# A change to a kernel

A Trainium2 kernel in raw Bass. Each change is traced through the code before it is run; then its result is given, and at the end why.

## The inputs

From the reference program:

~~~python
kernel_name = 'mk_prb_d1_jaxref_r8_c2dca7'
_drawn_inputs = setup_inputs
def setup_inputs(seed: int=0):
    np.random.seed(seed)
    _w = jnp.asarray
    def _L0_attn_setup():
        import math
        import jax, jax.numpy as jnp
        import numpy as np
        B, S, D, H = (1, 256, 256, 16)
        HD = D // H
        SCALE = HD ** (-0.5)
        EPS = 1e-05
        def _layernorm(y, w, b):
            mu = jnp.mean(y, -1, keepdims=True)
            var = jnp.mean((y - mu) ** 2, -1, keepdims=True)
            return (y - mu) * jax.lax.rsqrt(var + EPS) * w + b
        key = jax.random.key(seed)
        ks = jax.random.split(key, 8)
        std = D ** (-0.5)
        return {'x': jax.random.normal(ks[0], (B, S, D), jnp.float32), 'wq': jax.random.normal(ks[1], (D, D), jnp.float32) * std, 'wk': jax.random.normal(ks[2], (D, D), jnp.float32) * std, 'wv': jax.random.normal(ks[3], (D, D), jnp.float32) * std, 'wg': jax.random.normal(ks[4], (D, D), jnp.float32) * std, 'wo': jax.random.normal(ks[5], (D, D), jnp.float32) * std, 'ln_w': jnp.ones((D,), jnp.float32), 'ln_b': jnp.zeros((D,), jnp.float32)}
    _L0_attn_in = _L0_attn_setup()
    def _L0_ffn_setup():
        import jax, jax.numpy as jnp
        import numpy as np
        B, S, H = (1, 64, 256)
        I = 192
        E = 32
        K = 4
        SCALE = 1.8
        key = jax.random.key(seed)
        ks = jax.random.split(key, 9)
        init = lambda k, shape: jax.random.normal(k, shape, jnp.float32) * (1.0 / np.sqrt(shape[-1]))
        return {'x': jax.random.normal(ks[0], (B, S, H), jnp.float32), 'router_w': init(ks[1], (E, H)), 'router_b': jnp.zeros((E,), jnp.float32), 'gate_w': init(ks[2], (E, I, H)), 'up_w': init(ks[3], (E, I, H)), 'down_w': init(ks[4], (E, H, I)), 'shared_gate_w': init(ks[5], (I, H)), 'shared_up_w': init(ks[6], (I, H)), 'shared_down_w': init(ks[7], (H, I))}
    _L0_ffn_in = _L0_ffn_setup()
    _d = {'L0_attn_x': _L0_attn_in['x'], 'L0_attn_wq': _L0_attn_in['wq'], 'L0_attn_wk': _L0_attn_in['wk'], 'L0_attn_wv': _L0_attn_in['wv'], 'L0_attn_wg': _L0_attn_in['wg'], 'L0_attn_wo': _L0_attn_in['wo'], 'L0_attn_ln_w': _L0_attn_in['ln_w'], 'L0_attn_ln_b': _L0_attn_in['ln_b'], 'L0_ffn_router_w': _L0_ffn_in['router_w'], 'L0_ffn_router_b': _L0_ffn_in['router_b'], 'L0_ffn_gate_w': _L0_ffn_in['gate_w'], 'L0_ffn_up_w': _L0_ffn_in['up_w'], 'L0_ffn_down_w': _L0_ffn_in['down_w'], 'L0_ffn_shared_gate_w': _L0_ffn_in['shared_gate_w'], 'L0_ffn_shared_up_w': _L0_ffn_in['shared_up_w'], 'L0_ffn_shared_down_w': _L0_ffn_in['shared_down_w']}
    _x0 = _d['L0_attn_x']
    _d['L0_attn_x'] = jax.random.normal(jax.random.fold_in(jax.random.key(seed), 1), (2, 512, 256), dtype=_x0.dtype)
    del _x0
    return _d
def setup_inputs(seed=0):
    import zlib
    import numpy as np
    out = dict(_drawn_inputs(seed))
    spreads = {'L0_attn_ln_w': (1.0, 0.2), 'L0_attn_ln_b': (0.0, 0.1), 'L0_ffn_router_b': (0.0, 0.1)}
    factors = {}
    for name, (base, spread) in spreads.items():
        noise = np.random.default_rng([zlib.crc32(name.encode()), seed]).standard_normal(out[name].shape)
        drawn = base * np.exp(spread * noise) if base else spread * noise
        out[name] = jnp.asarray(drawn.astype(out[name].dtype))
    for name, factor in factors.items():
        out[name] = (out[name] * factor).astype(out[name].dtype)
    return out
~~~

## The kernel

This version passes the check below. Parts that the changes do not touch are left out, as marked.

~~~python
from contextlib import ExitStack
import numpy as np
import concourse.bass as bass
from concourse import mybir
F32 = mybir.dt.float32
BF16 = mybir.dt.bfloat16
U32 = mybir.dt.uint32
I32 = mybir.dt.int32
ALU = mybir.AluOpType
ACT = mybir.ActivationFunctionType
AX_X = mybir.AxisListType.X
P = 128
BATCH, SEQ, D = 2, 512, 256
TOK = BATCH * SEQ
NT = TOK // P
CPB = SEQ // P
KT = D // P
H, HD = 16, 16
HG = P // HD
SCALE = HD ** -0.5
EPS = 1e-5
# ... lines 22 to 28 stand in the diff
XW = KT * MB + D
EW = XW + P
PAIRS = E // 2
PW = 2 * EW
EARLY = 9
BATCH_IN = 3
# ... lines 35 to 40 left out
MAX_O = (TOPK * (TOK - P) // SUB) // SUBS
NB = E + MAX_O
O_BASE = (6, 9, 12, 14)
# ... lines 44 to 53 stand in the diff
C_QD = C_BM + P
C_KD = C_QD + KT * P
C_GC = C_KD + H
C_PM = C_GC + KT
# ... lines 58 to 65 stand in the diff
def head_of_slot(s):
    r, g, par = s // 4, s // 2 % 2, s % 2
    return HG * g + 2 * r + par
def constants():
# ... lines 70 to 79 left out
    for par in range(2):
        c[:, C_PM + par] = i // HD % 2 == par
# ... lines 82 to 90 stand in the diff
    c[:, C_ED:C_ED + E] = E * P - P - P * e[None, :]
    dist = i[None, :] - i[:, None]
# ... lines 93 to 117 left out
def build(nc, x, consts, decay, w_router, w_qkvg, w_out, lnwb, rbias, w_exp, w_ovf2, w_shared, xn_rows, xnt_rows, y_rows, out):
    with ExitStack() as ctx:
        def sb(name, shape, dt=F32):
            return ctx.enter_context(nc.sbuf_tensor(name, shape, dt))
        def sem(name):
            return ctx.enter_context(nc.semaphore(name))
# ... lines 124 to 129 stand in the diff
            n = int(np.prod(shape)) * mybir.dt.size(dt) // 4
            ap = arena[:, used[0]:used[0] + n]
            used[0] += n
            assert used[0] <= arena.shape[1]
            if dt != F32:
                ap = ap.bitcast(dt)
            if len(shape) == 2:
                ap = ap.rearrange("p (a b) -> p a b", a=shape[0])
            return ap
        def pair_weights(p):
            return w_mem[:, p * PW:(p + 1) * PW]
        x_sb = sb("x_sb", [P, NT, D])
        cst = sb("cst", [P, C_END])
        rw = sb("rw", [P, NA])
        codes = sb("codes", [P, NB, 2], U32)
        eid_row = sb("eid_row", [1, P + 1], I32)
# ... lines 146 to 152 left out
        topf = early(NT, TOPK)
        ex = early(NT, TOPK)
        exs = early(NT)
# ... lines 156 to 161 stand in the diff
        over_i = early(E, dt=I32)
        nsub = early(E)
        ends = early(E)
        ones_e = early(E)
        base = early(E)
        shift = early(E)
        slot_k = early(NA)
        slot_i = early(NA, dt=U32)
        blk_i = early(NA, dt=U32)
        pos_i = early(NA, dt=U32)
        blk_f = early(NA)
        pos_f = early(NA)
        inv = early(2 * NB)
        unused = early(NB)
        code_f = early(NB)
        le = early(E)
        rounds_i = early(1, dt=I32)
        eid = early(1)
        qk = early(2, 4 * P)
        assert used[0] - 4 * P >= 3 * PW
# ... lines 182 to 188 stand in the diff
        qeo = early(2, 2 * KT * P)
        qd = early(2, KT * P)
        v = early(2, D)
# ... lines 192 to 198 stand in the diff
        ktok = early(D)
        state = early(KT * P)
        pmask = early(KT * P)
        ystats = early(6)
# ... lines 203 to 209 stand in the diff
        ytok = early(2, D)
        yn = early(2, D)
# ... lines 212 to 215 left out
        xg_mem = sb("xg_mem", [P, RING * D])
        xg = xg_mem[:, :].rearrange("p (a b) -> p a b", a=RING)
        pos_hot = xg_mem[:, :].bitcast(BF16).rearrange("p (a b) -> p a b", a=NA)
# ... lines 219 to 227 stand in the diff
        silA = h_mem[:, 0:2 * P].rearrange("p (a b) -> p a b", a=2)
# ... lines 229 to 242 left out
        back = w_early[:, 0:NA * D].rearrange("p (t k d) -> p t k d", t=NT, k=TOPK)
# ... lines 244 to 249 stand in the diff
        x_in = [sem(f"x_in{i}") for i in range(NT // 2)]
# ... lines 251 to 254 left out
        wvg_in = sem("wvg_in")
# ... lines 256 to 261 stand in the diff
        lg_ps = sem("lg_ps")
# ... lines 263 to 296 left out
        xn_out = sem("xn_out")
# ... lines 298 to 303 left out
        mask_sb = sem("mask_sb")
        rank_ps = sem("rank_ps")
        rank_sb = sem("rank_sb")
        hot_sb = sem("hot_sb")
# ... lines 308 to 311 left out
        eid_sb = sem("eid_sb")
        codes_in = sem("codes_in")
        pool_go = sem("pool_go")
        tok_in = [sem(f"tok_in{i}") for i in range(RING)]
# ... lines 316 to 352 left out
        def states_before(t):
            return sum(1 for u in range(t) if u % CPB < CPB - 1)
# ... lines 355 to 357 left out
        def landed_with(p):
            return p // BATCH_IN * BATCH_IN + BATCH_IN - 1 if p < EARLY else p
        def later_rounds(eng, body):
            eng.wait_ge(eid_sb, 1)
# ... lines 362 to 366 left out
        def x_done(k):
            kind, n = SEQ_X[k]
# ... lines 369 to 379 stand in the diff
            sp.dma_start(lnb[:, :], lnwb[1].partition_broadcast(P)).then_inc(w_in, 16)
            for half in range(2):
                s = slice(half * NT // 2, (half + 1) * NT // 2)
                sp.wait_ge(xn_done, (half + 1) * NT // 2)
                sp.dma_start(xn_rows.rearrange("(t p) d -> p t d", p=P)[:, s, :], xn[:, s, :]).then_inc(xn_out, 16)
            sp.wait_ge(xnT_sb, NT // 2)
            sp.dma_start(xnt_rows, xnT[:, :, :].rearrange("p g n -> p (g n)")).then_inc(xnt_out, 16)
            def pairs_in(p, n):
                sp.dma_start(w_mem[:, p * PW:(p + n) * PW], w_exp[:, p * PW:(p + n) * PW]).then_inc(we_in[p + n - 1], 16)
            def overflow_in(first, signal):
                for j in range(SUBS):
# ... lines 391 to 398 stand in the diff
            sp.wait_ge(kt_ps, states_before(NT))
            sp.wait_ge(xnt_out, 16)
            for p in range(EARLY, PAIRS):
                if p == EARLY + 3:
                    sp.wait_ge(res_sb, NT)
                sp.wait_ge(we_in[p - 2 if p > EARLY else p - 1], 16)
                pairs_in(p, 1)
            sp.wait_ge(we_in[PAIRS - 1], 16)
            sp.dma_start(ws_mem[:, :], w_shared).then_inc(ws_in, 16)
            for j in range(STATIC_O):
                need(sp, od_ps, j)
                overflow_in(SUBS * j, wo_in[j])
            sp.wait_ge(xt_ps, len(X_ORDER))
            sp.dma_start(xg_mem[:, :], xnt_rows).then_inc(xnt_in, 16)
            def later(q):
                sp.wait_ge(l_idx, q + 1)
                overflow_in(SUBS * STATIC_O + SUBS * q, l_w)
            later_rounds(sp, later)
            for w in range(YRING):
                sp.wait_ge(sent[w], 16 * SENT[w])
            sp.wait_ge(l_end, 1)
            y_v = y_rows.rearrange("(k t p) d -> t p k d", t=NT, p=P)
            for t in range(NT):
                sp.dma_start(back[:, t], y_v[t]).then_inc(back_in[t], 16)
            for t in TOTAL_ORDER:
                sp.wait_ge(tot_sb[t], sum(n == t for pair in DVE_PARTS for n, _, _ in pair) + (t in POOL_TILES))
                sp.dma_start(out_v[:, t, :], x_sb[:, t, :]).then_inc(out_done, 16)
            sp.wait_ge(out_done, 16 * NT)
        @block.scalar
        def _(act):
            act.dma_start(cst[:, :], consts).then_inc(c_in, 16)
# ... lines 430 to 432 left out
            act.dma_start(rb[:, :], rbias.partition_broadcast(P)).then_inc(r_in, 16)
# ... lines 434 to 440 stand in the diff
            def take_values_gate(t):
# ... lines 442 to 446 left out
            def take_transposed(t):
                act.wait_ge(trb_ps, t + 1)
                nc.scalar.copy(zT[:, :], ps_po[:, D:2 * D]).then_inc(trb_sb, 1)
            def take_outputs(t):
                act.wait_ge(y_ps, t + 1)
                nc.scalar.copy(yT[:, :], ps_y[:, 0:D]).then_inc(yt_sb, 1)
            def take_output_tokens(t):
                act.wait_ge(yt_ps, t + 1)
                nc.scalar.copy(ytok[:, t % 2, :], ps_y[:, D:2 * D]).then_inc(ytok_sb, 1)
# ... lines 456 to 484 left out
            def copies(s, half):
                for b, base in enumerate(O_BASE):
# ... lines 487 to 489 left out
                    for j in range(SUBS):
                        if when[j] == (s, half):
                            if b == 0 and j == 0:
                                act.wait_ge(eid_sb, 1)
# ... lines 494 to 517 left out
                    gate_overflow(osil_sb)
# ... lines 519 to 526 stand in the diff
                if t + 1 < NT:
# ... lines 528 to 539 stand in the diff
                if t == 0:
# ... lines 541 to 570 left out
        def _(pool):
            steps = [0]
            def step(ins):
                steps[0] += 1
                ins.then_inc(pool_seq, 1)
                pool.wait_ge(pool_seq, steps[0])
            def mask_queries(t):
# ... lines 578 to 581 left out
                for par in range(2):
                    nc.gpsimd.tensor_scalar(qeo[:, t % 2, par * KT * P:(par + 1) * KT * P], q,
                                            cst[:, C_PM + par:C_PM + par + 1], None, ALU.mult).then_inc(q_ready, 1)
                nc.gpsimd.tensor_tensor(qd[:, t % 2, :], q, cst[:, C_QD:C_QD + KT * P], ALU.mult).then_inc(q_ready, 1)
# ... lines 586 to 592 stand in the diff
                                        ).then_inc(nm_sb, 1)
            def gate_output(t):
# ... lines 595 to 597 left out
                step(nc.gpsimd.tensor_tensor(z1[:, :], yn[:, t % 2, :], lnw[:, :], ALU.mult))
                step(nc.gpsimd.tensor_tensor(z1[:, :], z1[:, :], lnb[:, :], ALU.add))
                pool.wait_ge(vg_sb, 2 * (t + 1))
                nc.gpsimd.tensor_tensor(z[:, t % 2, :], z1[:, :], gate[:, t % 3, :], ALU.mult).then_inc(z_sb, 1)
            def column(b):
                return b[1] if b[0] == "P" else E + b[1]
# ... lines 604 to 609 stand in the diff
                c = column(SEQ_X[k])
                nc.gpsimd.indirect_dma_start(
                    xg[:, k % RING, :], None, xn_rows, bass.IndirectOffsetOnAxis(ap=codes[:, c, 0:1], axis=0),
                ).then_inc(tok_in[k % RING], 16)
# ... lines 614 to 621 left out
            def spread_values(t):
# ... lines 623 to 625 left out
                for par in range(2):
                    nc.gpsimd.tensor_copy(
                        vz[:, t % 2, :].rearrange("p (h c) -> p h c", c=2 * CT)[:, :, par * 3 * HD:par * 3 * HD + HD],
# ... lines 629 to 639 stand in the diff
                if t + 1 < NT:
# ... lines 641 to 643 left out
                if t + 1 < NT:
# ... lines 645 to 652 stand in the diff
            for k in range(RING, RING + AHEAD):
                gather(k)
            for k in range(len(SEQ_X)):
                if k + RING + AHEAD < len(SEQ_X):
                    gather(k + RING + AHEAD)
# ... lines 658 to 671 left out
            for i, n in enumerate(POOL_TILES):
                pool.wait_ge(sadd_sb, n + 1)
                for k in range(TOPK):
                    pool.wait_ge(wtd_sb, TOPK * i + k + 1)
                    ins = nc.gpsimd.tensor_tensor(x_sb[:, n, :], x_sb[:, n, :], back[:, n, k, :], ALU.add)
                    if k < TOPK - 1:
                        step(ins)
                    else:
                        ins.then_inc(tot_sb[n], 1)
        @block.vector
        def _(dve):
            steps = [0]
            def step(ins):
# ... lines 685 to 710 stand in the diff
                return nc.vector.bn_stats(stats[:, t, :], x_sb[:, t, :])
            def aggregate(t):
                return nc.vector.bn_aggr(mv[:, t, :], stats[:, t, :])
# ... lines 714 to 735 stand in the diff
                dve.wait_ge(lg_ps, NT)
                dve.wait_ge(r_in, 32)
                ins = nc.vector.tensor_tensor(logits[:, :, :], ps_po[:, 0:NT * E].rearrange("p (t e) -> p t e", t=NT),
                                              rb[:, :].unsqueeze(1).broadcast_to([P, NT, E]), ALU.add)
                ins.then_inc(lg_sb, 1)
            def choose_experts():
                dve.wait_ge(lg_sb, 1)
                for t in range(NT):
                    last = nc.vector.max(top[:, t, :], logits[:, t, :])
                step(last)
                for t in range(NT):
                    last = nc.vector.max_index(topi[:, t, :], top[:, t, :], logits[:, t, :])
                step(last)
                nc.vector.tensor_tensor(ex[:, :, :], top[:, :, 0:TOPK], top[:, :, 0:1].broadcast_to([P, NT, TOPK]),
                                        ALU.subtract).then_inc(soft_in, 1)
                step(nc.vector.tensor_copy(topf[:, :, :], topi[:, :, 0:TOPK]))
# ... lines 752 to 760 stand in the diff
                step(nc.vector.reciprocal(exs[:, :], exs[:, :]))
                nc.vector.scalar_tensor_tensor(rw[:, :].rearrange("p (t k) -> p t k", k=TOPK), ex[:, :, :], RSCALE,
                                               exs[:, :].unsqueeze(2).broadcast_to([P, NT, TOPK]), ALU.mult, ALU.mult)
            def take_ranks():
                dve.wait_ge(rank_ps, 1)
                r = ps_qk[:, D:2 * D].rearrange("p (t e) -> p t e", t=NT)
                nc.vector.tensor_tensor(ranks[:, :, :], r, cst[:, C_EB:C_EB + E].unsqueeze(1).broadcast_to([P, NT, E]),
                                        ALU.add)
# ... lines 769 to 775 stand in the diff
                step(nc.vector.tensor_copy(nsub[:, :], over_i[:, :]))
                dve.wait_ge(pool_cst, 1)
                step(nc.vector.tensor_tensor_scan(ends[:, :], ones_e[:, :], nsub[:, :], 0.0, ALU.mult, ALU.add))
                step(nc.vector.tensor_tensor(base[:, :], ends[:, :], nsub[:, :], ALU.subtract))
                step(nc.vector.scalar_tensor_tensor(shift[:, :], base[:, :], float(SUB), cst[:, C_ED:C_ED + E],
                                                    ALU.mult, ALU.add))
                step(nc.vector.tensor_tensor(spill[:, :, :], spill[:, :, :],
                                             shift[:, :].unsqueeze(1).broadcast_to([P, NT, E]), ALU.mult))
                step(nc.vector.tensor_tensor(ranks[:, :, :], ranks[:, :, :], spill[:, :, :], ALU.add))
                step(nc.vector.tensor_tensor(
# ... lines 786 to 791 stand in the diff
                                             ALU.logical_shift_right))
# ... lines 793 to 808 stand in the diff
            def make_codes():
                dve.wait_ge(inv_sb, 1)
                nc.vector.tensor_scalar(unused[:, :], inv[:, 0:NB], 0.0, cst[:, C_FILL:C_FILL + 1],
                                        ALU.is_equal, ALU.mult)
                step(nc.vector.tensor_scalar(code_f[:, :], inv[:, 0:NB], float(P), float(-P), ALU.mult, ALU.add))
                step(nc.vector.tensor_tensor(code_f[:, :], code_f[:, :], unused[:, :], ALU.add))
                step(nc.vector.tensor_tensor(codes[:, 0:NB, 1], code_f[:, :], inv[:, NB:2 * NB], ALU.add))
                nc.vector.tensor_scalar(codes[:, 0:NB, 0], codes[:, 0:NB, 1], TOK - 1, None,
                                        ALU.bitwise_and).then_inc(codes_in, 1)
                step(nc.vector.tensor_scalar(rounds_i[0:1, :], ends[0:1, E - 1:E], float(STATIC_O * SUBS - SUBS + 1),
                                             float(-(STATIC_O * SUBS - SUBS + 1)), ALU.max, ALU.add))
                nc.vector.tensor_scalar(eid_row[:, P:P + 1], rounds_i[0:1, :], SUBS.bit_length() - 1, None,
                                        ALU.logical_shift_right)
                step(nc.vector.tensor_scalar(le[:, :], ends[:, :], cst[:, C_PI:C_PI + 1], None, ALU.is_le))
                step(nc.vector.reduce_sum(eid[:, :], le[:, :], AX_X))
                nc.vector.tensor_scalar(eid[:, :], eid[:, :], float(E - 1), None, ALU.min).then_inc(eid_in, 1)
            def take_block_experts():
                dve.wait_ge(eid_ps, 1)
                nc.vector.tensor_copy(eid_row[:, 0:P], ps_qk[0:1, 0:P]).then_inc(eid_sb, 1)
            def decay_scores(t, r):
# ... lines 829 to 836 stand in the diff
                dve.wait_ge(kt_ps, states_before(t) + 1)
                nc.vector.tensor_tensor(ktok[:, :].rearrange("p (h d) -> p h d", h=H),
                                        ps_po[:, 0:D].rearrange("p (h d) -> p h d", h=H),
                                        cst[:, C_KD:C_KD + H].unsqueeze(2).broadcast_to([P, H, HD]),
                                        ALU.mult).then_inc(kt_sb, 1)
            def update_state(t):
                dve.wait_ge(pr_ps, states_before(t) + 1)
                first = t % CPB == 0
                to = state if first else pmask
                ins = nc.vector.tensor_tensor(to[:, :].rearrange("p (g n) -> p g n", g=KT),
                                              ps_po[:, 0:KT * P].rearrange("p (g n) -> p g n", g=KT),
                                              cst[:, C_BM:C_BM + P].unsqueeze(1).broadcast_to([P, KT, P]), ALU.mult)
                if first:
                    ins.then_inc(st_sb, 1)
# ... lines 851 to 857 left out
            def add_residual(t):
                dve.wait_ge(o_ps, t + 1)
                nc.vector.tensor_tensor(x_sb[:, t, :], x_sb[:, t, :], ps_po[:, D:2 * D], ALU.add).then_inc(res_sb, 1)
            def output_moments(t):
# ... lines 862 to 865 left out
                nc.vector.tensor_scalar(yhalf[:, :], ymv[:, 1:2], EPS, -0.5, ALU.add, ALU.mult).then_inc(mo_sb, 1)
            def multiply_unit(n):
# ... lines 868 to 870 left out
                nc.vector.tensor_tensor(hA[:, n % 4, :], silA[:, n % 2, :], gu[:, P:2 * P], ALU.mult).then_inc(h_sb, 1)
                half = slice(0, I2) if n % 2 == 0 else slice(I2, P)
                nc.vector.tensor_tensor(hC[half, p % 2, :], silC[0:I2, n % 2, :], gu[0:I2, c], ALU.mult).then_inc(h_sb, 1)
# ... lines 874 to 877 left out
            def multiply_overflow(signal):
                nc.vector.tensor_tensor(hO[:, 0:P], silO[:, 0:P], ps_og[:, P:2 * P], ALU.mult).then_inc(signal, 1)
                nc.vector.tensor_tensor(hO[:, P:I], silO[:, P:I], ps_og[:, 2 * P:2 * P + I2], ALU.mult).then_inc(signal, 1)
# ... lines 881 to 905 left out
                    overflow_result(O_BASE.index(s - 2))
# ... lines 907 to 937 stand in the diff
                    add_residual(NT - 2)
                if s == 2:
                    add_residual(NT - 1)
# ... lines 941 to 955 left out
            def shared_hidden(i):
                dve.wait_ge(ssil_sb, 2 * (i + 1))
                need(dve, sdn_ps, 2 * (i - 1))
                nc.vector.tensor_tensor(hSA[:, i % 2, :], silSA, ps_sa[i % 2][:, 2 * P:4 * P], ALU.mult).then_inc(sh_sb, 1)
# ... lines 960 to 963 left out
            def add_shared(i):
                for j in range(2):
                    n = 2 * i + j
                    dve.wait_ge(sdn_ps, n + 1)
                    nc.vector.tensor_tensor(x_sb[:, n, :], x_sb[:, n, :], ps_dn[j][:, 0:D], ALU.add).then_inc(sadd_sb, 1)
# ... lines 969 to 972 left out
            for pair in DVE_PARTS:
# ... lines 974 to 976 left out
                for k in range(TOPK):
                    for n, lo, hi in pair:
# ... lines 979 to 981 left out
                        else:
                            dve.wait_ge(dve_step, done[n, lo])
                        a = n * TOPK + k
                        ins = nc.vector.scalar_tensor_tensor(x_sb[:, n, lo:hi], back[:, n, k, lo:hi], rw[:, a:a + 1],
                                                             x_sb[:, n, lo:hi], ALU.mult, ALU.add)
                        if k < TOPK - 1:
                            steps[0] += 1
                            done[n, lo] = steps[0]
                            ins.then_inc(dve_step, 1)
                        else:
                            ins.then_inc(tot_sb[n], 1)
        @block.tensor
        def _(pe):
            def warm_up(n):
                for _ in range(n):
                    nc.tensor.matmul(ps_y[:, :], ones_bf[:, :], ones_bf[:, :].unsqueeze(1).broadcast_to([P, 4, P]),
                                     start=True, stop=True)
            pe.wait_ge(ones_sb, 1)
            warm_up(WARM_UP)
# ... lines 1001 to 1018 stand in the diff
                last.then_inc(lg_ps, 1)
            def route_ranks():
                pe.wait_ge(pool_cst, 1)
                pe.wait_ge(mask_sb, 1)
                nc.tensor.matmul(ps_qk[:, D:2 * D], lt_bf[:, :], mask[:, :, :].rearrange("p t e -> p (t e)"),
                                 start=True, stop=False, skip_group_check=True)
                for t in range(NT - 1):
                    after = NT - 1 - t
                    nc.tensor.matmul(ps_qk[:, D + (t + 1) * E:2 * D].rearrange("p (t e) -> p t e", e=E), ones_bf[:, :],
                                     mask[:, t:t + 1, :].broadcast_to([P, after, E]),
                                     start=False, stop=True, skip_group_check=True)
                for t in range(NT):
                    last = nc.tensor.matmul(ps_qk[:, 0:E], ones_bf[:, :], mask[:, t, :],
                                            start=False, stop=(t == NT - 1), skip_group_check=True)
                last.then_inc(rank_ps, 1)
            def route_inverse():
                pe.wait_ge(hot_sb, 1)
                for a in range(NA):
                    last = nc.tensor.matmul(ps_qk[:, 0:2 * NB], pos_hot[:, a, :], blk_code[:, a, :],
                                            start=(a == 0), stop=(a == NA - 1))
# ... lines 1039 to 1055 stand in the diff
                last.then_inc(qk_ps, 1)
            def project_vg(t):
# ... lines 1058 to 1086 left out
            def route(t):
# ... lines 1088 to 1092 left out
                if t == T_EXPERT:
                    pe.wait_ge(eid_in, 1)
                    nc.tensor.matmul(ps_qk[0:1, 0:P], eid[:, :], ident[:, :], start=True, stop=True).then_inc(eid_ps, 1)
# ... lines 1096 to 1143 left out
            def transpose_pair(p):
                for j in range(2):
                    k = AT["P", 2 * p + j]
                    pe.wait_ge(tok_in[k % RING], 16 * (k // RING + 1))
# ... lines 1148 to 1224 left out
            def expert_step(s):
# ... lines 1226 to 1238 left out
                if s in O_BASE:
                    k = AT["O", O_BASE.index(s)]
                    pe.wait_ge(tok_in[k % RING], 16 * (k // RING + 1))
                    pe.wait_ge(res_sb, NT)
                    transpose_overflow(xg[:, k % RING, :]).then_inc(xt_ps, 1)
# ... lines 1244 to 1259 left out
            warm_up(WARM_UP // 4)
            pe.wait_ge(xnT_sb, 1)
            pe.wait_ge(wqk_in, 16)
# ... lines 1263 to 1277 stand in the diff
                    transpose_outputs(t - 1)
# ... lines 1279 to 1284 stand in the diff
                if more:
                    project_vg(t + 1)
# ... lines 1287 to 1292 stand in the diff
                weigh_values(t)
                if t % CPB < CPB - 1:
# ... lines 1295 to 1389 left out
    xn_rows = nc.dram_tensor("xn_rows", (TOK, D), F32, kind="Internal").ap()
# ... lines 1391 to 1395 left out
~~~

## The check

Each version is built for the chip and then run in the instruction-level simulator with its race detector on. The run must end, and the outputs must be finite and agree with the reference within bounds. A version can fail by a data race, a semaphore race, a deadlock, NaN or inf, wrong values, a read of memory that it has not written, or a refusal by the build. The simulator fills memory that was never written with NaN and refuses most reads of bytes that still belong to an earlier tile. The race detector takes semaphore waits and drains, with what follows from them, as order. Queue order serves between TensorE's matmuls and transposes, except in the row-tile case below; on another engine it does not order a compute instruction's write after an earlier compute instruction's read, whatever the distance. It also counts as data races, when nothing orders them, two engines on one PSUM bank and 32-partition quadrant, reads included; two matmuls from different row tiles of one tiling mode into one bank and quadrant; and two Pool instructions in which different Q7 cores both read or both write the same 16 partitions, the cores being counted from each operand's start partition. A wait on an engine's compute instruction covers its earlier compute instructions. Most reads of SBUF or PSUM bytes last written under another tensor's name are refused, padding included.

## Change 1, to the kernel above

~~~diff
--- before.py
+++ after.py
@@ -22,7 +22,6 @@
 E, TOPK, I = 32, 4, 192
 I2 = I - P
 RSCALE = 1.8
-RSQRT_MAGIC = 0x5F3759DF
 ROWS = TOK * TOPK
 NA = NT * TOPK
 MB = 3 * P
@@ -44,10 +43,10 @@
 RING = 8
 AHEAD = 4
 YRING = 4
-T_RANK, T_INVERT, T_EXPERT = 1, 4, 5
+T_RANK, T_INVERT, T_EXPERT = 1, 5, 6
 DVE_PARTS, POOL_TILES = (((1, 0, D), (2, 0, D)), ((4, 0, D), (5, 0, D)), ((7, 0, D // 2), (7, D // 2, D))), (0, 3, 6)
 TOTAL_ORDER = (1, 2, 0, 4, 5, 3, 6, 7)
-WARM_UP = 16
+WARM_UP = 20
 CT = 32
 C_ID = 0
 C_BM = C_ID + P
@@ -58,8 +57,7 @@
 C_IO = C_PM + 2
 C_PI = C_IO + P
 C_FILL = C_PI + 1
-C_TK = C_FILL + 1
-C_LT = C_TK + NA
+C_LT = C_FILL + 1
 C_EB = C_LT + P
 C_ED = C_EB + E
 C_END = C_ED + E
@@ -82,9 +80,6 @@
     c[:, C_IO:C_IO + P] = i[None, :]
     c[:, C_PI] = i
     c[:, C_FILL] = ROWS + P + i
-    for t in range(NT):
-        for k in range(TOPK):
-            c[:, C_TK + t * TOPK + k] = 1 + k * NT + t
     c[:, C_LT:C_LT + P] = i[:, None] < i[None, :]
     e = np.arange(E)
     c[:, C_EB:C_EB + E] = P * e[None, :]
@@ -124,6 +119,7 @@
         w_mem = sb("w_mem", [P, PAIRS * PW + SUBS * OW])
         w_early = w_mem[:, 0:EARLY * PW]
         arena = w_mem[:, EARLY * PW:PAIRS * PW + SUBS * OW]
+        xn = w_mem[:, (EARLY - BATCH_IN) * PW:(EARLY - BATCH_IN) * PW + NT * D].rearrange("p (t d) -> p t d", t=NT)
         o_mem = w_mem[:, PAIRS * PW:PAIRS * PW + SUBS * OW]
         used = [0]
         def early(*shape, dt=F32):
@@ -156,6 +152,7 @@
         chosen = early(NA, E, dt=BF16)
         mask = early(NT, E, dt=BF16)
         lt_bf = early(P, dt=BF16)
+        iota_bf = early(P, dt=BF16)
         ones_bf = early(P, dt=BF16)
         ranks = early(NT, E)
         spill = early(NT, E)
@@ -182,7 +179,6 @@
         vz = early(2, H * CT)
         dec = early(H * P)
         st = early(H * P)
-        xn = st.rearrange("p (t d) -> p t d", t=NT)
         wo = early(KT, D)
         lnw = early(D)
         lnb = early(D)
@@ -192,7 +188,7 @@
         stats = early(NT, 6)
         mv = early(NT, 2)
         rstd = early(NT)
-        var = early(NT)
+        var_eps = early(NT)
         newton = early(NT)
         half_v = early(NT)
         gate = early(3, D)
@@ -203,7 +199,7 @@
         yhalf = early(1)
         ynewton = early(1)
         yvar = early(1)
-        minus_half = early(1)
+        minus_half = early(NT)
         ymv = early(2)
         yrstd = early(2)
         shift_y = early(2)
@@ -219,9 +215,9 @@
         xb_mem = sb("xb_mem", [P, 5 * KT * P])
         xbT = xb_mem[:, 0:4 * KT * P].rearrange("p (a b) -> p a b", a=2)
         xbO = xb_mem[:, 4 * KT * P:5 * KT * P]
-        blk_hot = xb_mem[:, 0:NA * NB // 2].bitcast(BF16).rearrange("p (a b) -> p a b", a=NA)
         y_mem = sb("y_mem", [P, YRING * D])
         ysb = y_mem[:, :].rearrange("p (a b) -> p a b", a=YRING)
+        mask_half = y_mem[:, 0:NT * E].bitcast(BF16).rearrange("p (t k e) -> p t k e", t=NT, k=TOPK // 2)
         prod = y_mem[:, 0:NA * E].rearrange("p (a b) -> p a b", a=NA)
         h_mem = sb("h_mem", [P, 12 * P + 2 * I + 2 * P])
         blk_code = h_mem[:, 0:NA * NB].bitcast(BF16).rearrange("p (a b) -> p a b", a=NA)
@@ -244,6 +240,7 @@
         bank = [ctx.enter_context(nc.psum_tensor(f"bank{i}", [P, 512], F32)) for i in range(8)]
         ps_tr, ps_qk, ps_vg, ps_sg, ps_s0, ps_s1, ps_y, ps_po = bank
         ps_s = [ps_s0, ps_s1, ps_sg, ps_tr]
+        ps_f = [ps_s0, ps_y, ps_po, ps_y]
         ps_xt, ps_gu, ps_dn, ps_og, ps_ot = [ps_qk, ps_vg], [ps_s0, ps_s1], [ps_sg, ps_tr], ps_y, ps_po
         ps_sa, ps_sc = ps_xt, ps_gu
         ident = cst[:, C_ID:C_ID + P]
@@ -256,6 +253,8 @@
         d_in = sem("d_in")
         dve_step = sem("dve_step")
         pool_seq = sem("pool_seq")
+        mom_sb = sem("mom_sb")
+        pow_sb = sem("pow_sb")
         xn_done = sem("xn_done")
         xnT_ps = sem("xnT_ps")
         xnT_sb = sem("xnT_sb")
@@ -369,11 +368,14 @@
             return X_AT[kind, n - n % 2 if kind == "P" else n] + 1
         @block.sync
         def _(sp):
-            for u in range(NT // 2):
+            def tokens_in(u):
                 s = slice(2 * u, 2 * u + 2)
                 sp.dma_start(x_sb[:, s, :], x_v[:, s, :]).then_inc(x_in[u], 16)
+            tokens_in(0)
             sp.dma_start(wqkvg[:, :, 0:2 * D], w_qkvg[:, :, 0:2 * D]).then_inc(wqk_in, 16)
             sp.dma_start(wqkvg[:, :, 2 * D:4 * D], w_qkvg[:, :, 2 * D:4 * D]).then_inc(wvg_in, 16)
+            for u in range(1, NT // 2):
+                tokens_in(u)
             sp.dma_start(dec[:, :], decay).then_inc(d_in, 16)
             sp.dma_start(wo[:, :, :], w_out).then_inc(w_in, 16)
             sp.dma_start(lnw[:, :], lnwb[0].partition_broadcast(P)).then_inc(w_in, 16)
@@ -391,8 +393,10 @@
                     e = sp.value_load(eid_row[0:1, bass.ds(first + j, 1)], min_val=0, max_val=E - 1)
                     sp.dma_start(o_mem[I2:P, j * OW + XW:(j + 1) * OW], w_ovf2[bass.ds(e * I2, I2), :]).then_inc(signal, 16)
             for p in range(0, EARLY, BATCH_IN):
+                if p + BATCH_IN == EARLY:
+                    sp.wait_ge(xnT_ps, NT // 2)
+                    sp.wait_ge(xn_out, 32)
                 pairs_in(p, BATCH_IN)
-            sp.wait_ge(xn_out, 32)
             sp.wait_ge(eid_sb, 1)
             sp.wait_ge(qk_ps, NT)
             sp.wait_ge(vg_ps, NT)
@@ -434,7 +438,7 @@
             def take_features(u):
                 act.wait_ge(xnT_ps, u + 1)
                 nc.scalar.copy(xnT[:, :, 2 * u * P:2 * (u + 1) * P],
-                               ps_s[u % 2][:, :].rearrange("p (g n) -> p g n", g=KT)).then_inc(xnT_sb, 1)
+                               ps_f[u][:, :].rearrange("p (g n) -> p g n", g=KT)).then_inc(xnT_sb, 1)
             def take_queries_keys(t):
                 act.wait_ge(qk_ps, t + 1)
                 nc.scalar.copy(qk[:, t % 2, :], ps_qk[:, :]).then_inc(qk_sb, 1)
@@ -519,8 +523,6 @@
             take_features(0)
             take_queries_keys(0)
             take_values_gate(0)
-            for u in range(1, NT // 2):
-                take_features(u)
             for t in range(NT):
                 if t >= 1:
                     take_output_tokens(t - 1)
@@ -528,12 +530,17 @@
                     take_queries_keys(t + 1)
                 else:
                     take_pair_tokens(0)
+                if t == 0:
+                    take_features(1)
+                    take_features(2)
                 if t >= 2:
                     take_transposed(t - 2)
                 if t + 1 < NT:
                     take_values_gate(t + 1)
                 else:
                     take_pair_tokens(1)
+                if t == 0:
+                    take_features(3)
                 if t >= 1:
                     normalise_output(t - 1)
                 take_outputs(t)
@@ -586,7 +593,7 @@
             def output_scale(t):
                 s = slice(t % 2, t % 2 + 1)
                 pool.wait_ge(mo_sb, t + 1)
-                step(nc.gpsimd.tensor_tensor(yrstd[:, s], yvar[:, :], minus_half[:, :], ALU.pow))
+                step(nc.gpsimd.tensor_tensor(yrstd[:, s], yvar[:, :], minus_half[:, 0:1], ALU.pow))
                 step(nc.gpsimd.tensor_scalar(ynewton[:, :], yrstd[:, s], yrstd[:, s], yhalf[:, :], ALU.mult, ALU.mult))
                 step(nc.gpsimd.tensor_scalar(yrstd[:, s], ynewton[:, :], 1.5, yrstd[:, s], ALU.add, ALU.mult))
                 nc.gpsimd.tensor_scalar(shift_y[:, s], yrstd[:, s], ymv[:, 0:1], -1.0, ALU.mult, ALU.mult
@@ -604,6 +611,7 @@
             def gather(k):
                 if k == 0:
                     pool.wait_ge(codes_in, 1)
+                    pool.wait_ge(xn_out, 32)
                 if k >= RING:
                     pool.wait_ge(xt_ps, x_done(k - RING))
                 pool.sem_inc(pool_go, 1)
@@ -629,11 +637,17 @@
                         v[:, t % 2, :].rearrange("p (h d) -> p h d", d=2 * HD)[:, :, par * HD:(par + 1) * HD]
                     ).then_inc(vz_sb, 1)
             nc.gpsimd.memset(ones_bf[:, :], 1.0).then_inc(ones_sb, 1)
+            step(nc.gpsimd.memset(minus_half[:, :], -0.5))
+            def token_scale(i, s):
+                pool.wait_ge(mom_sb, i + 1)
+                nc.gpsimd.tensor_tensor(rstd[:, s], var_eps[:, s], minus_half[:, s], ALU.pow).then_inc(pow_sb, 1)
+            token_scale(0, slice(0, 2))
+            nc.gpsimd.memset(ones_e[:, :], 1.0)
+            step(nc.gpsimd.memset(vz[:, :, :], 0.0))
+            token_scale(1, slice(2, NT))
             pool.wait_ge(c_in, 16)
-            nc.gpsimd.memset(ones_e[:, :], 1.0)
-            nc.gpsimd.memset(minus_half[:, :], -0.5)
+            nc.gpsimd.tensor_copy(iota_bf[:, :], cst[:, C_IO:C_IO + P])
             nc.gpsimd.tensor_copy(lt_bf[:, :], cst[:, C_LT:C_LT + P]).then_inc(pool_cst, 1)
-            step(nc.gpsimd.memset(vz[:, :, :], 0.0))
             mask_queries(0)
             spread_values(0)
             for t in range(NT):
@@ -645,8 +659,8 @@
                     spread_values(t + 1)
                 if t >= 1:
                     gate_output(t - 1)
-                if t >= T_EXPERT:
-                    for k in range(3 * (t - T_EXPERT), min(3 * (t - T_EXPERT) + 3, RING)):
+                if t >= T_INVERT:
+                    for k in range(3 * (t - T_INVERT), min(3 * (t - T_INVERT) + 3, RING)):
                         gather(k)
             output_scale(NT - 1)
             gate_output(NT - 1)
@@ -685,26 +699,12 @@
                 steps[0] += 1
                 ins.then_inc(dve_step, 1)
                 dve.wait_ge(dve_step, steps[0])
-            def inverse_sqrt(y, variance, v, a, h, between=()):
-                fill = iter(between)
-                def link(ins):
-                    steps[0] += 1
-                    ins.then_inc(dve_step, 1)
-                    next(fill, lambda: None)()
-                    dve.wait_ge(dve_step, steps[0])
-                nc.vector.tensor_scalar(h, variance, EPS, -0.5, ALU.add, ALU.mult)
-                link(nc.vector.tensor_scalar(v, variance, EPS, None, ALU.add))
-                link(nc.vector.tensor_scalar(a.bitcast(I32), v.bitcast(I32), 1, None, ALU.logical_shift_right))
-                link(nc.vector.tensor_scalar(y.bitcast(I32), a.bitcast(I32), -1, RSQRT_MAGIC, ALU.mult, ALU.add))
-                for _ in range(3):
-                    if y.shape[-1] == 1:
-                        link(nc.vector.scalar_tensor_tensor(a, y, y, h, ALU.mult, ALU.mult))
-                    else:
-                        link(nc.vector.tensor_tensor(a, y, y, ALU.mult))
-                        link(nc.vector.tensor_tensor(a, a, h, ALU.mult))
-                    link(nc.vector.scalar_tensor_tensor(y, a, 1.5, y, ALU.add, ALU.mult))
-                for f in fill:
-                    f()
+            def refine(i, s):
+                y, a, h = rstd[:, s], newton[:, s], half_v[:, s]
+                dve.wait_ge(pow_sb, i + 1)
+                step(nc.vector.tensor_tensor(a, y, y, ALU.mult))
+                step(nc.vector.tensor_tensor(a, a, h, ALU.mult))
+                step(nc.vector.scalar_tensor_tensor(y, a, 1.5, y, ALU.add, ALU.mult))
             def moments(t):
                 if t % 2 == 0:
                     dve.wait_ge(x_in[t // 2], 16)
@@ -714,22 +714,25 @@
             def normalise(t):
                 nc.vector.tensor_scalar(xn[:, t, :], x_sb[:, t, :], mv[:, t, 0:1], rstd[:, t:t + 1],
                                         ALU.subtract, ALU.mult).then_inc(xn_done, 1)
-            dve.wait_ge(x_in[0], 16)
+            def scale_moments(s):
+                nc.vector.tensor_scalar(var_eps[:, s], mv[:, s, 1], EPS, None, ALU.add)
+                nc.vector.tensor_scalar(half_v[:, s], mv[:, s, 1], EPS, -0.5, ALU.add, ALU.mult).then_inc(mom_sb, 1)
             moments(0)
             step(moments(1))
             aggregate(0)
             step(aggregate(1))
-            inverse_sqrt(rstd[:, 0:2], mv[:, 0:2, 1], var[:, 0:2], newton[:, 0:2], half_v[:, 0:2],
-                         [lambda: None] * 4 + [lambda: moments(2), lambda: moments(3)])
+            scale_moments(slice(0, 2))
+            refine(0, slice(0, 2))
             normalise(0)
             normalise(1)
-            for t in range(4, NT):
+            for t in range(2, NT):
                 last = moments(t)
             step(last)
             for t in range(2, NT):
                 last = aggregate(t)
             step(last)
-            inverse_sqrt(rstd[:, 2:NT], mv[:, 2:NT, 1], var[:, 2:NT], newton[:, 2:NT], half_v[:, 2:NT])
+            scale_moments(slice(2, NT))
+            refine(1, slice(2, NT))
             for t in range(2, NT):
                 normalise(t)
             def take_logits():
@@ -752,9 +755,9 @@
                 step(nc.vector.tensor_tensor(
                     chosen[:, :, :], cst[:, C_IO:C_IO + E].unsqueeze(1).broadcast_to([P, NA, E]),
                     topf[:, :, :].rearrange("p t k -> p (t k)").unsqueeze(2).broadcast_to([P, NA, E]), ALU.is_equal))
-                with nc.allow_low_precision(reason="the sums are 0 or 1"):
-                    nc.vector.tensor_reduce(mask[:, :, :], chosen[:, :, :].rearrange("p (t k) e -> p t e k", k=TOPK),
-                                            AX_X, ALU.add).then_inc(mask_sb, 1)
+                by_k = chosen[:, :, :].rearrange("p (t k) e -> p t k e", k=TOPK)
+                step(nc.vector.tensor_tensor(mask_half[:, :, :, :], by_k[:, :, 0:2], by_k[:, :, 2:4], ALU.add))
+                nc.vector.tensor_tensor(mask[:, :, :], mask_half[:, :, 0], mask_half[:, :, 1], ALU.add).then_inc(mask_sb, 1)
             def weigh_choices():
                 dve.wait_ge(soft_ex, 1)
                 step(nc.vector.reduce_sum(exs[:, :], ex[:, :, :], AX_X))
@@ -769,7 +772,7 @@
                 nc.vector.tensor_scalar(spill[:, :, :], r, float(P), None, ALU.is_ge)
                 nc.vector.tensor_scalar(over_i[:, :], ps_qk[:, 0:E], float(P), float(SUB - 1 - P), ALU.max, ALU.add
                                         ).then_inc(rank_sb, 1)
-            def assign_slots():
+            def rank_slots():
                 dve.wait_ge(rank_sb, 1)
                 step(nc.vector.tensor_scalar(over_i[:, :], over_i[:, :], SUB.bit_length() - 1, None,
                                              ALU.logical_shift_right))
@@ -786,6 +789,7 @@
                     prod[:, :, :].rearrange("p (t k) e -> p t k e", k=TOPK),
                     chosen[:, :, :].rearrange("p (t k) e -> p t k e", k=TOPK),
                     ranks[:, :, :].unsqueeze(2).broadcast_to([P, NT, TOPK, E]), ALU.mult))
+            def assign_slots():
                 step(nc.vector.reduce_sum(slot_k[:, :], prod[:, :, :], AX_X))
                 step(nc.vector.tensor_copy(slot_i[:, :], slot_k[:, :]))
                 step(nc.vector.tensor_scalar(blk_i[:, :], slot_i[:, :], P.bit_length() - 1, None,
@@ -793,16 +797,18 @@
                 step(nc.vector.tensor_scalar(pos_i[:, :], slot_i[:, :], P - 1, None, ALU.bitwise_and))
                 nc.vector.tensor_copy(blk_f[:, :], blk_i[:, :])
                 step(nc.vector.tensor_copy(pos_f[:, :], pos_i[:, :]))
-            def one_hot_positions():
-                nc.vector.tensor_tensor(pos_hot[:, :, :], cst[:, C_IO:C_IO + P].unsqueeze(1).broadcast_to([P, NA, P]),
-                                        pos_f[:, :].unsqueeze(2).broadcast_to([P, NA, P]), ALU.is_equal)
-            def one_hot_blocks():
-                step(nc.vector.tensor_tensor(blk_hot[:, :, :], cst[:, C_IO:C_IO + NB].unsqueeze(1).broadcast_to([P, NA, NB]),
-                                             blk_f[:, :].unsqueeze(2).broadcast_to([P, NA, NB]), ALU.is_equal))
-                nc.vector.tensor_tensor(blk_code[:, :, 0:NB], blk_hot[:, :, :],
-                                        cst[:, C_TK:C_TK + NA].unsqueeze(2).broadcast_to([P, NA, NB]), ALU.mult)
-                nc.vector.tensor_scalar(blk_code[:, :, NB:2 * NB], blk_hot[:, :, :], cst[:, C_PI:C_PI + 1], None,
-                                        ALU.mult).then_inc(hot_sb, 1)
+            def one_hot_positions(part):
+                for a in range(part * NA // 2, (part + 1) * NA // 2):
+                    nc.vector.tensor_scalar(pos_hot[:, a, :], iota_bf[:, :], pos_f[:, a:a + 1], None, ALU.is_equal)
+            def code_blocks():
+                for a in range(NA):
+                    code = float(1 + a % TOPK * NT + a // TOPK)
+                    last = nc.vector.tensor_scalar(blk_code[:, a, 0:NB], iota_bf[:, 0:NB], blk_f[:, a:a + 1], code,
+                                                   ALU.is_equal, ALU.mult)
+                step(last)
+            def code_rows():
+                nc.vector.tensor_scalar(blk_code[:, :, NB:2 * NB], blk_code[:, :, 0:NB], 0.0, cst[:, C_PI:C_PI + 1],
+                                        ALU.is_gt, ALU.mult).then_inc(hot_sb, 1)
             def take_inverse():
                 dve.wait_ge(inv_ps, 1)
                 nc.vector.tensor_copy(inv[:, :], ps_qk[:, 0:2 * NB]).then_inc(inv_sb, 1)
@@ -829,8 +835,6 @@
                 dve.wait_ge(sc_ps, 4 * t + r + 1)
                 if t == 0 and r == 0:
                     dve.wait_ge(d_in, 16)
-                    dve.wait_ge(xn_out, 32)
-                    dve.wait_ge(xnT_ps, NT // 2)
                 nc.vector.tensor_tensor(st[:, 4 * r * P:4 * (r + 1) * P], ps_s[r][:, :],
                                         dec[:, 4 * r * P:4 * (r + 1) * P], ALU.mult).then_inc(sc_sb, 1)
             def decay_keys(t):
@@ -907,31 +911,37 @@
             for t in range(NT):
                 for r in range(HG // 2):
                     decay_scores(t, r)
-                if t == 0:
-                    take_logits()
                 if t % CPB > 0:
                     update_state(t - 1)
                 if t >= 1:
                     output_moments(t - 1)
+                if t == T_RANK + 1:
+                    rank_slots()
+                if t == T_RANK + 2:
+                    assign_slots()
+                    one_hot_positions(0)
+                if t == T_RANK + 3:
+                    one_hot_positions(1)
+                    code_blocks()
+                if t == T_INVERT:
+                    code_rows()
+                if t >= 2:
+                    add_residual(t - 2)
+                if t == 0:
+                    take_logits()
+                if t % CPB < CPB - 1:
+                    decay_keys(t)
+                if t == 0:
+                    choose_experts()
                 if t == T_RANK:
                     take_ranks()
-                    assign_slots()
                 if t == T_RANK + 1:
                     weigh_choices()
-                    one_hot_positions()
-                if t == T_RANK + 2:
-                    one_hot_blocks()
                 if t == T_INVERT:
                     take_inverse()
                     make_codes()
                 if t == T_EXPERT:
                     take_block_experts()
-                if t >= 2:
-                    add_residual(t - 2)
-                if t % CPB < CPB - 1:
-                    decay_keys(t)
-                if t == 0:
-                    choose_experts()
             def finish_attention(s):
                 if s == 0:
                     output_moments(NT - 1)
@@ -1001,18 +1011,17 @@
             pe.wait_ge(c_in, 16)
             def transpose_tokens(u):
                 pe.wait_ge(xn_done, 2 * u + 2)
-                if u >= 2:
-                    pe.wait_ge(xnT_sb, u - 1)
+                if u == 3:
+                    pe.wait_ge(xnT_sb, 2)
                 for g in range(KT):
                     for j in range(2):
                         o = (2 * g + j) * P
-                        last = nc.tensor.transpose(ps_s[u % 2][:, o:o + P], xn[:, 2 * u + j, g * P:(g + 1) * P], ident)
+                        last = nc.tensor.transpose(ps_f[u][:, o:o + P], xn[:, 2 * u + j, g * P:(g + 1) * P], ident)
                 last.then_inc(xnT_ps, 1)
             def router_logits(t):
                 if t == 0:
                     pe.wait_ge(r_in, 32)
-                if t % 2 == 0:
-                    pe.wait_ge(xnT_sb, t // 2 + 1)
+                    pe.wait_ge(xnT_sb, NT // 2)
                 for g in range(KT):
                     last = nc.tensor.matmul(ps_po[:, t * E:(t + 1) * E], xnT[:, g, t * P:(t + 1) * P], wr[:, g, :],
                                             start=(g == 0), stop=(g == KT - 1))
@@ -1039,17 +1048,14 @@
                 last.then_inc(inv_ps, 1)
             def tokens(g, t):
                 return xnT[:, g, t * P:(t + 1) * P]
-            def project_qk(t, between=lambda m: None):
+            def project_qk(t):
                 if t >= 1:
                     pe.wait_ge(qk_sb, t)
                 if t == T_RANK + 2:
                     pe.wait_ge(rank_sb, 1)
                 if t == T_INVERT + 2:
                     pe.wait_ge(inv_sb, 1)
-                if t == T_EXPERT + 2:
-                    pe.wait_ge(eid_sb, 1)
                 for m in range(2 * KT):
-                    between(m)
                     for g in range(KT):
                         last = nc.tensor.matmul(ps_qk[:, m * P:(m + 1) * P], wqkvg[:, g, m * P:(m + 1) * P],
                                                 tokens(g, t), start=(g == 0), stop=(g == KT - 1))
@@ -1263,15 +1269,13 @@
             project_qk(0)
             pe.wait_ge(wvg_in, 16)
             project_vg(0)
-            for u in range(1, NT // 2):
-                transpose_tokens(u)
-            def some_logits(m):
-                for t in range(m * NT // 4, (m + 1) * NT // 4):
-                    router_logits(t)
-            project_qk(1, some_logits)
+            project_qk(1)
             for t in range(NT):
                 more = t + 1 < NT
                 scores(t)
+                if t == 0:
+                    transpose_tokens(1)
+                    transpose_tokens(2)
                 if t % CPB > 0:
                     chunk_products(t - 1)
                 if t >= 1:
@@ -1279,6 +1283,7 @@
                 if 1 <= t < NT - 1:
                     project_qk(t + 1)
                 if not more:
+                    pe.wait_ge(eid_sb, 1)
                     transpose_pair(0)
                 if t >= 2:
                     transpose_back(t - 2)
@@ -1287,6 +1292,10 @@
                     route(t)
                 else:
                     transpose_pair(1)
+                if t == 0:
+                    transpose_tokens(3)
+                    for n in range(NT):
+                        router_logits(n)
                 if t >= 2:
                     project_out(t - 2)
                 from_state(t)
~~~

### Trace

1. Hunks in order.
 - RSQRT_MAGIC goes. T_INVERT 4→5, T_EXPERT 5→6, WARM_UP 16→20. The C_TK columns leave `cst`.
 - `xn` moves from `st` to `w_mem` at pair 6. `iota_bf` is added, `var` becomes `var_eps`, and `minus_half` grows to NT.
 - `blk_hot` goes; `mask_half` is laid on `y_mem`. `ps_f` names banks for the feature transposes. Semaphores `mom_sb` and `pow_sb` are added.
 - SP reorders the loads and guards the third early batch.
 - ACT spreads `take_features` over t=0.
 - Pool computes pow for the token scale, builds `iota_bf`, and gains an `xn_out` wait in `gather`.
 - DVE gets a new rsqrt, mask, slot and one-hot code, and a reordered loop.
 - PE transposes 1 to 3 and the logits move into t=0, and the `eid_sb` wait moves.

2. `xn` placement. XW = 2·384+256 = 1024, EW = 1152, PW = 2304. `xn` covers floats 13824 to 15872. Do early weights overwrite it? Batches p=0 and p=3 fill 0 to 13824. Batch p=6 satisfies `p + BATCH_IN == EARLY`, so it waits `xnT_ps` 4 (all PE transposes) and `xn_out` 32 (both row DMAs). Every reader of `xn` precedes that write. The writer and readers use the name `w_mem`.

3. Removed DVE waits on `xn_out` and `xnT_ps` in `decay_scores`. They protected `xn` inside `st`, and that alias is gone. The gathers read `xn_rows`, so something must order them after the row stores. `gather(0)` now has `pool.wait_ge(xn_out, 32)`, ahead of every other gather on Pool.

4. Token scale. DVE writes `var_eps`, then `half_v` with `mom_sb`. Pool waits 1, runs pow on [P,2] and raises `pow_sb`; DVE waits 1 in `refine`. The second round uses 2 and 2. `minus_half` is filled under `step` before the first pow. `half_v` is safe to read because `pow_sb` follows `mom_sb`. The three Newton instructions each step, so `normalise` reads finished `rstd`. Could Pool and DVE lock? DVE's second `mom_sb` needs only `x_in`, whose loads on SP wait on nothing. Pow plus one Newton step has the same form as `output_scale`.

5. Feature banks. Transposes 0 go to ps_s0, and `pe.wait_ge(xnT_sb, 1)` comes before `project_qk(0)`, hence before `scores(0)`. Transposes 1 go to ps_y, which only PE warm-up wrote, and TensorE writes land in issue order. Transposes 2 go to ps_po. Transposes 3 reuse ps_y after `xnT_sb` 2, which means features 1 have been read. `router_logits(0)` overwrites ps_po after `xnT_sb` 4, and `weigh_values(0)` follows that wait too, so ps_y has no ACT reader left.

6. Does t=0 lock? ACT runs qk(1), features 1, features 2, vg(1), features 3. PE runs `project_qk(1)`, scores(0), transposes 1 and 2, `project_vg(1)`, transposes 3, logits. Each ACT item has its producer earlier on PE, and transposes 3 need only features 1. SP waits `xnT_sb` 4 after issuing `dec`, `wo` and the norm weights, so nothing at t=0 depends on later SP work. Tokens of tile 1 are in features 0; `project_qk(2)` runs at t=1, after the wait for 4.

7. Does the key transpose at t=0 overwrite logits in ps_po before `take_logits`? The PE wait for it is in omitted lines. DVE still takes logits before `decay_keys(0)`, so that requirement is not newly created; the deciding line is unseen.

8. Mask. `mask_half` has 8·2·32 = 512 bf16, 256 floats of `y_mem`, matching `NT * E`. The first add steps and the second reads it. `prod` overwrites those bytes in `rank_slots`; is that write ordered after the read? `take_ranks` waits `rank_ps`, PE got there through `mask_sb`, and `mask_sb` fires when the read completes. Sums of 0 or 1 are exact in bf16. Elementwise adds replace the reduction that carried the precision allowance; the Trainium skill does not say what a builder checks there.

9. Slots and one-hots. `rank_slots` (t=2) waits `rank_sb`, set on the last instruction of `take_ranks` (t=1), and `pool_cst`, which covers the earlier `iota_bf` copy. `assign_slots` at t=3 ends in a step covering `blk_f` and `pos_f`. `one_hot_positions(0)` does a=0..15, part 1 does 16..31. The code for a=0 is 1, for a=5 it is 1+8+1 = 10, for a=31 it is 1+24+7 = 32; the old table gives 1+k·8+t, the same. Integers up to 127 fit bf16 exactly. `code_rows` at t=5 reads stepped `blk_code`; positive codes become the partition number. `hot_sb` on its last instruction covers `pos_hot`.

10. Schedule at t=5. DVE issues `code_rows` before `add_residual(3)`. PE route(5) waits `hot_sb`, then `project_out(3)` raises o_ps 4. Had the order been reversed it would lock; as printed it does not. `take_inverse` follows `decay_keys(5)`, whose keys PE transposes after route(5). Pool's `gather(0)` now waits `codes_in` in the same iteration, but after `gate_output(4)`, and DVE 5 and PE 5 need only Pool work issued before that: queries 5 and values 5 were prepared in iteration 4.

11. ps_qk afterwards. `project_qk(7)` runs at loop t=6 and waits `inv_sb`, since T_INVERT+2 = 7. Route(6) writes the expert row; T_EXPERT+2 = 8 never comes, so the old guard would be dead. The new `pe.wait_ge(eid_sb, 1)` stands before `transpose_pair(0)` at t=7, which is the next ps_qk writer. DVE 6 needs nothing from PE 7 after that wait. The ACT-read guard inside `route` is omitted.

12. Later pairs overwrite routing buffers after `eid_sb`, which covers DVE's `iota_bf` reads. xg_mem, still holding `pos_hot`, is refilled only after `codes_in`, hence after `inv_ps`. Arena growth is 64+7 floats while `cst` loses 32; the arena total cannot be formed from printed lines. The `3 * PW` assertion only gains margin.

13. Forecast. No printed line leaves a fault. The riskiest access is `xn` inside the weight region, closed by the two SP waits before the third batch; next is the reuse of ps_y and ps_po, closed by `xnT_sb` 2 and 4. The residue is the omitted logits guard and the arena total. A pass is expected.

Verdict before the run: it passes the check (chance of passing: 81 in 100).

### Result

The version passed the check. It also gave the right result on a Trainium2 chip.

## Why change 1 passed

A near version failed with a data race:

~~~text
RaceCondition: Single-core race (core 0)
READ(xn_rows) without proper synchronization with prior op WRITE(xn_rows) that updates xn_out to 16, but this READ only waited on xn_out >= 0. Both are SDMA packets (numbered per (queue, engine) ring, over the whole run, in the order their producers registered them): prior is packets on HWDGE queue of SP (qSPDynamicHW) engines 0,1,2,3,4,5,6,7,8,9,10,11,12,13,14,15 (#10 on engine 0); current is packet #0 on SWDGE queue 0 (qPoolDynamic) engine 0: different DMA queues, and nothing but a waited semaphore orders packets across queues. Remedy: wait the earlier DMA's semaphore before issuing the late [cut]
[cut]
~~~

From that version to this one:

~~~diff
--- before.py
+++ after.py
@@ -612,4 +612,5 @@
                 if k == 0:
                     pool.wait_ge(codes_in, 1)
+                    pool.wait_ge(xn_out, 32)
                 if k >= RING:
                     pool.wait_ge(xt_ps, x_done(k - RING))
~~~

The place most easily broken is `xn_rows` in DRAM. SP stores it with two DMAs that each add 16 to `xn_out`; the Pool `indirect_dma_start` in `gather` reads it on another DMA queue.

Before the change, DVE waited `xn_out` 32 in `decay_scores(0, 0)`. DVE raises `codes_in` later, so Pool's wait on `codes_in` carried that order to the gathers. Moving `xn` out of `st` let this DVE wait go, and with it the only printed order for `xn_rows`. The `xn_out` wait on SP does not reach Pool before the gathers by any printed line.

The version keeps the order with `pool.wait_ge(xn_out, 32)` at `k == 0`, ahead of every gather on that engine. 32 is the full count of both stores.

The near version lacks just this line. Its message names the pair: a READ of `xn_rows` on the SWDGE queue that "only waited on xn_out >= 0", against the SP write that brings `xn_out` to 16. The deciding rule is in the message: "nothing but a waited semaphore orders packets across queues". The Trainium skill's page on DMA bandwidth and descriptors agrees: a DMA that reads what an earlier one wrote must wait on its completion semaphore. The full version also gave the right result on a chip; the near version's behaviour on a chip is not run.

The trace in hindsight. The forecast was right. Step 3 decided it: it saw that the removed DVE waits left the gathers to be ordered, and closed this with the Pool wait. Step 13 ranked the `xn` bytes in `w_mem` as the riskiest access; the near version's run shows a real fault at `xn_rows` instead.

Step 4 is false in "DVE's second `mom_sb` needs only `x_in`". The second `scale_moments` also follows `refine(0, ...)`, which waits `pow_sb` 1; Pool gives that after `mom_sb` 1, so there is still no cycle.

Steps 7, 11 and 12 left the logits guard, the ACT-read guard in `route` and the arena total open on left-out lines. The result settles all three for this version, along with the precision check in step 8.

To carry over. When a buffer moves and the waits that guarded its old alias are removed, list what else those waits ordered through later semaphores. Here a DMA on another queue that reads the stored rows needed its own wait on the full count.
